# A change to a kernel

A Trainium2 kernel in raw Bass. Each change is traced through the code before it is run; then its result is given, and at the end why.

## The inputs

From the reference program:

~~~python
kernel_name = 'mk_gps_d1_gnn_r32_90b7ad'
~~~

The reference program's inputs, by name, type and shape:

~~~text
x: float32 [3125, 256]
src: int32 [50000]
dst: int32 [50000]
L0_gnn_W1: float32 [256, 512]
L0_gnn_b1: float32 [512]
L0_gnn_g1: float32 [512]
L0_gnn_bt1: float32 [512]
L0_gnn_W2: float32 [512, 256]
L0_gnn_b2: float32 [256]
L0_gnn_g2: float32 [256]
L0_gnn_bt2: float32 [256]
L0_gnn_eps_gin: float32 []
L0_mix_Wq: float32 [4, 256, 256]
L0_mix_Wk: float32 [4, 256, 256]
L0_mix_Wv: float32 [4, 256, 256]
L0_mix_Wo: float32 [4, 256, 256]
L0_mix_bo: float32 [4, 256]
L0_mix_ln1_g: float32 [4, 256]
L0_mix_ln1_b: float32 [4, 256]
L0_mix_W1: float32 [4, 256, 1024]
L0_mix_b1: float32 [4, 1024]
L0_mix_W2: float32 [4, 1024, 256]
L0_mix_b2: float32 [4, 256]
L0_mix_ln2_g: float32 [4, 256]
L0_mix_ln2_b: float32 [4, 256]
L0_ffn_router_w: float32 [8, 256]
L0_ffn_w1: float32 [8, 256, 256]
L0_ffn_b1: float32 [8, 256]
L0_ffn_w2: float32 [8, 256, 256]
L0_ffn_b2: float32 [8, 256]
~~~

## The kernel

This version passes the check below. Parts that the changes do not touch are left out, as marked.

~~~python
from contextlib import ExitStack
import concourse.bass as bass
from concourse import mybir
F32 = mybir.dt.float32
F16 = mybir.dt.float16
I32 = mybir.dt.int32
U32 = mybir.dt.uint32
ALU = mybir.AluOpType
ACT = mybir.ActivationFunctionType
AX = mybir.AxisListType.X
ds = bass.ds
N, D, L, E = 3125, 256, 4, 8
P = 128
TT = 125
TG = 5
GT = TT * TG
NG = N // GT
NT = N // TT
KC = D // P
FF = 4 * D
FC = FF // P
# ... lines 22 to 31 left out
GF = 2 * D
GC = GF // P
W_UP = 64.0
# ... lines 35 to 37 left out
PAIRS = ((0, 250), (250, 250), (500, 125))
# ... lines 39 to 43 left out
def build(nc, a, stop=""):
    ctx = ExitStack()
    with ctx:
# ... lines 47 to 50 left out
        X = sb("X", [TT, NT * D], F32)
        Z = sb("Z", [TT, (NT + 1) * D], F32)
        ft32 = sb("FT", [P, KC * N], F32)[:, :]
        FT = ft32.bitcast(F16).rearrange("p (s c n) -> p s c n", s=2, c=KC)
        KV = sb("KV", [P, 12800], F32)
        WAs = sb("WAs", [P, 2, WA], F16)
        wb32 = sb("WBs", [P, WB], F32)[:, :]
        hid32 = sb("HID", [P, FC * GT], F32)[:, :]
        WBs = wb32.bitcast(F16).rearrange("p (s n) -> p s n", s=2)
        HID = hid32.bitcast(F16).rearrange("p (s c n) -> p s c n", s=2, c=FC)
        H1 = sb("H1", [TT, TG, D], F32)
        QS = sb("QS", [TT, TG, D], F32)
# ... lines 63 to 70 left out
        IDF = sb("IDF", [P, P], F32)
# ... lines 72 to 82 left out
        CTXA = hid32[:, 3500:3500 + KC * P].rearrange("p (c n) -> p c n", c=KC)
        CTXM = hid32[:, 3200:3200 + KC * P].rearrange("p (c n) -> p c n", c=KC)
        CTX = hid32[:, 4000:4000 + KC * P].bitcast(F16).rearrange("p (s c n) -> p s c n", s=2, c=KC)
        M = sb("M", [P, 2, KC, D], F16)
        KR = KV[:, 0:KC * N].rearrange("p (c n) -> p c n", c=KC)
        V = KV[:TT, KC * N:KC * N + NT * D].bitcast(F16).rearrange("p (s n) -> p s n", s=2)
        KE = hid32[:, 0:KC * GT].rearrange("p (c n) -> p c n", c=KC)
        KT = hid32[:TT, KC * GT:KC * GT + 2 * TG * P].bitcast(F16).rearrange(
            "p (s m j c) -> p s m j c", s=2, m=KC, j=TG)
        XIN = QS
        DSTI, DSTF = KV[:TT, 0:ER].bitcast(I32), KV[:TT, ER:2 * ER]
        JUNK = KV[:TT, 2 * ER:2 * ER + NT * ER].rearrange("p (t n) -> p t n", t=NT)
        ONES = hid32[:, 2800:2800 + P]
        CNT = sb("CNT", [TT, NT + 1], F32)
        SEG = sb("SEG", [P, NT + 1], F32)
        GRI = sb("GRI", [P, NT], I32)
        GRF = hid32[:, 2400:2400 + 5 * (NT + 1)].rearrange("p (k t) -> p k t", k=5)
        KIDI = sb("KIDI", [P, 2], I32)
        KIDX = sb("KIDX", [P, 2, 2], F32)
        GMK = hid32[:, 2600:2600 + 4 * NT].rearrange("p (h k t) -> p h k t", h=2, k=2)
# ... lines 103 to 106 left out
        IOTI = hid32[:, 0:TT].bitcast(I32)
        SELF = hid32[:2 * L, 200:200 + L * TT].rearrange("p (l c) -> p l c", l=L)
        BSF = hid32[:2 * L, 800:800 + 2 * D]
        BSR = hid32[:2 * L, 1400:1400 + 2 * D]
        BSH = hid32[:2 * L, 2000:2000 + D].bitcast(F16)
        EVEN = hid32[:2 * L, 2300:2302]
        IOTA = sb("IOTA", [P, TT], F16)
        IDXR = sb("IDXR", [P, RING, 4], I32)
        LOC = sb("LOC", [P, RING, 2], F32)
        OH = sb("OH", [P, RING, 2, TT], F16)
        GAT = KV[:, 0:RING * 2 * D].bitcast(F16).rearrange("p (r c n) -> p r c n", r=RING, c=2)
# ... lines 118 to 125 stand in the diff
        ID64 = sb("ID64", [TT, TT], F16)
        MWC = 8195
        MWS = MWC // NG
        MW = KV[:, 0:MWC].bitcast(F16).rearrange("p (s n) -> p s n", s=2)
        STM = wb32[:, KC * GF:KC * GF + MWS]
        RW = sb("RW", [P, 2, KC * E], F16)
        RWF = wb32[:, 3600:3600 + 2 * KC * E].rearrange("p (s n) -> p s n", s=2)
        EB1 = sb("EB1", [P, E * KC], F32)
        EB2 = wb32[:E, 3300:3300 + D]
        LG = Z[:, 0:NT * E].rearrange("p (t e) -> p t e", e=E)
        RT = Z[:, NT * E:9 * NT * E].rearrange("p (k t e) -> p k t e", k=8, e=E)
        RM = Z[:, 2000:2000 + 6 * NT].rearrange("p (k t) -> p k t", k=6)
        R8 = sb("R8", [TT, E], F32)
        R8I = sb("R8I", [TT, E], I32)
        CB = Z[:, 9 * NT * E:10 * NT * E].rearrange("p (t e) -> p t e", e=E)
# ... lines 141 to 146 stand in the diff
        KTP = [b.rearrange("p b c -> p (b c)")[:TT, :TG * P].rearrange("p (j c) -> p j c", j=TG)
               for b in (FFP[:, 0:2, :], PT[:, :, :])]
        class Unit:
            def __init__(self, k):
                self.ST = sb(f"ST{k}", [TT, TG, 6], F32)
                self.MV = sb(f"MV{k}", [TT, TG, 2], F32)
                self.VE = sb(f"VE{k}", [TT, TG], F32)
                self.RS = sb(f"RS{k}", [TT, TG], F32)
                self.MR = sb(f"MR{k}", [TT, TG], F32)
                self.stats = sem(f"ln{k}_stats")
                self.moments = sem(f"ln{k}_moments")
                self.scales = sem(f"ln{k}_scales")
                self.h = sem(f"ln{k}_h")
                self.turned = sem(f"ln{k}_turned")
                self.hi = sem(f"ln{k}_hi")
                self.lo = sem(f"ln{k}_lo")
        UX, U1, U2, U3 = Unit("x"), Unit("1"), Unit("2"), Unit("3")
        names = """list_step bn_step x_loaded x_used xn_hl_hi xn_hl_lo xn_stored z_init consts consts0 prm0_loaded prm_loaded wa_loaded wa_used wa_split wb_loaded wb_used wb_split k_mm k_evac k_max v_hi q_max qv_mm qv_evac q_exp q_sum q_rinv q_norm q_turned q_hi q_lo kmax_all k_bias ke ke_turned kt_hi kt_lo ctx_zero ctx_mm ctx_acc ctx_lo m_mm m_lo ao_mm ao_evac f1_mm g_hi g_lo f2_mm f2_evac eps_ready out_stored xhl_free held dst_loaded cnt cnt_mm g_list list_ready consts1 bias_step oh_loc oh_done agg_mm agg_add gw_loaded zs z_turned zt t_mm t_evac t_stat bn_mv bn_b xhl_loaded xhl_used th_relu th_hi th_lo y_mm y_evac y_stat r_relu r_turned x1 x_in_loaded x_in_used x_plus mw_loaded mw_used mw_split rw_lo x_tok log_mm log rt comb cbg cb_turned ct cb_mm cb_add e1_mm eg_hi eg_lo e2_mm e_out""".split()
        S = {n: sem(n) for n in names}
# ... lines 166 to 171 stand in the diff
        def xt(t):
            return X[:, ds(t * D, D)]
        def ft(part, k, off, w):
            return FT[:, part, k, ds(off, w)]
        @block.sync
        def _(sp):
            sp.dma_start(X[:, 0:TG * D].rearrange("p (j d) -> p j d", j=TG),
                         a["x"][0:GT, :].rearrange("(j p) d -> p j d", j=TG)).then_inc(S["x_loaded"], 16)
# ... lines 180 to 182 left out
            sp.dma_start(BSF, a["bias"]).then_inc(S["prm0_loaded"], 16)
            sp.sem_inc(S["xhl_free"], 1)
            def load_x(g):
                sp.dma_start(X[:, ds(g * (TG * D), TG * D)].rearrange("p (j d) -> p j d", j=TG),
# ... lines 187 to 192 left out
            def store_xn(g):
                sp.wait_ge(S["xn_hl_lo"], g + 1)
                sp.dma_start(a["xn_hl"].rearrange("(g j p) d -> g p j d", g=NG, j=TG)[ds(g, 1)]
                             .rearrange("a p j d -> p (a j) d"), XHL).then_inc(S["xn_stored"], 16)
                sp.wait_ge(S["xn_stored"], 16 * g + 16)
                sp.sem_inc(S["xhl_free"], 1)
# ... lines 199 to 213 left out
            with sp.Fori(0, L) as l:
                sp.wait_ge(U1.lo, 15 * l + 13)
# ... lines 216 to 230 left out
            sp.wait_ge(S["f2_evac"], L * NG * TG + 1)
            sp.dma_start(GW1, a["gw1"]).then_inc(S["gw_loaded"], 16)
            sp.dma_start(GPR[:, :], a["gprm"]).then_inc(S["gw_loaded"], 16)
            sp.dma_start(RWF[:, 0, :], a["rw"]).then_inc(S["gw_loaded"], 16)
            sp.dma_start(EB1[:, :], a["eb1"]).then_inc(S["gw_loaded"], 16)
            sp.dma_start(EB2, a["eb2"]).then_inc(S["gw_loaded"], 16)
            with sp.Fori(0, NG) as g:
# ... lines 238 to 247 stand in the diff
            with sp.Fori(0, NG) as g:
                sp.wait_ge(S["e_out"], g * (E * TG) + E * TG + 1)
                sp.dma_start(a["out"].rearrange("(g j p) d -> g p j d", g=NG, j=TG)[ds(g, 1)].rearrange("a p j d -> p (a j) d"),
                             X[:, ds(g * (TG * D), TG * D)].rearrange("p (j d) -> p j d", j=TG))\
                    .then_inc(S["out_stored"], 16)
            sp.wait_ge(S["out_stored"], 16 * NG)
        @block.gpsimd
        def _(pool):
            pool.sem_inc(S["wa_used"], 1)
            pool.sem_inc(S["wb_used"], 1)
            pool.sem_inc(S["q_norm"], 1)
            pool.sem_inc(S["x_tok"], 1)
            pool.memset(EXPO[:, :], -0.5).then_inc(S["consts0"], 1)
            pool.memset(IDF[:, :], 0.0).then_inc(S["consts0"], 1)
            pool.memset(MASK[:, :], 1.0).then_inc(S["consts0"], 1)
            pool.memset(SELF, W_UP).then_inc(S["consts0"], 1)
            pool.iota(KIDI[:, :], pattern=[[P, 2]], base=0, channel_multiplier=1).then_inc(S["consts0"], 1)
            pool.iota(IOTI, pattern=[[1, TT]], base=0, channel_multiplier=0).then_inc(S["consts0"], 1)
            pool.iota(R8I[:, :], pattern=[[-1, E]], base=E, channel_multiplier=0).then_inc(S["consts0"], 1)
            pool.wait_ge(S["consts0"], 7)
            pool.affine_select(out=IDF[:, :], in_=IDF[:, :], compare_op=ALU.not_equal, fill=1.0, base=0,
# ... lines 269 to 272 left out
            pool.affine_select(out=SELF, in_=SELF, compare_op=ALU.is_ge, fill=0.0, base=0,
                               pattern=[[-2, L], [0, TT]], channel_multiplier=1).then_inc(S["consts0"], 1)
            pool.wait_ge(S["consts0"], 10)
            pool.affine_select(out=SELF, in_=SELF, compare_op=ALU.is_ge, fill=0.0, base=1,
                               pattern=[[2, L], [0, TT]], channel_multiplier=-1).then_inc(S["consts1"], 1)
            hold(pool, S["consts1"], 1)
# ... lines 279 to 284 left out
            pool.memset(Z[:, NT * D:(NT + 1) * D], 0.0).then_inc(S["consts"], 1)
            pool.memset(ONES, 1.0).then_inc(S["consts"], 1)
            pool.memset(CNT[:, 0:1], 0.0).then_inc(S["consts"], 1)
            pool.memset(CNT[:, NT:NT + 1], float(ER)).then_inc(S["consts"], 1)
            pool.tensor_scalar(ID64[:, :], IDF[:TT, :TT], W_UP, 0.0, ALU.mult, ALU.add).then_inc(S["consts"], 1)
            def rstd(U, u):
                hold(pool, U.moments, (u + 1) * TG)
                pool.tensor_scalar(U.VE[:, :], U.MV[:, :, 1], 1.0, EPS, ALU.mult, ALU.add).then_inc(U.scales, 1)
                pool.wait_ge(U.scales, 3 * u + 1)
                pool.tensor_tensor(U.RS[:, :], U.VE[:, :], EXPO[:TT, 0:TG], ALU.pow).then_inc(U.scales, 1)
                pool.wait_ge(U.scales, 3 * u + 2)
                pool.tensor_tensor(U.MR[:, :], U.MV[:, :, 0], U.RS[:, :], ALU.mult).then_inc(U.scales, 1)
            def split_a(i, g):
                hold(pool, S["wa_split"], 3 * i + 1)
                pool.tensor_scalar(STA[:, :], STA[:, :], W_UP, 0.0, ALU.mult, ALU.add).then_inc(S["wa_split"], 1)
# ... lines 300 to 329 left out
            with pool.Fori(0, L) as l:
# ... lines 331 to 340 left out
                hold(pool, S["ke"], (l + 1) * NG * KC)
                gathers(l * NG, range(0, 6))
                rstd(U2, l * NG)
                gathers(l * NG, range(6, RING))
                with pool.Fori(0, NG - 1) as g:
                    n = l * NG + g
                    gathers(n + 1, range(0, 9))
                    rstd(U2, n + 1)
                    gathers(n + 1, range(9, RING))
                    rstd(U1, n + NG)
                    split_a(n + NG, g)
                split_a(l * NG + 2 * NG - 1, NG - 1)
                rstd(U1, l * NG + 2 * NG - 1)
            def bn_scales(i, chunks, g0, b0):
                pool.wait_ge(S["bn_mv"], (GC, GC + KC)[i])
                pool.tensor_scalar(BVE[:, 0, :chunks], BMV[:, :chunks, 1], 1.0, EPS, ALU.mult, ALU.add).then_inc(S["bn_step"], 1)
                pool.wait_ge(S["bn_step"], 4 * i + 1)
                pool.tensor_tensor(BVE[:, 1, :chunks], BVE[:, 0, :chunks], EXPO[:, :chunks], ALU.pow).then_inc(S["bn_step"], 1)
                pool.wait_ge(S["bn_step"], 4 * i + 2)
                pool.tensor_tensor(BVE[:, 2, :chunks], BVE[:, 1, :chunks], GPR[:, g0:g0 + chunks], ALU.mult).then_inc(S["bn_step"], 1)
                pool.wait_ge(S["bn_step"], 4 * i + 3)
                pool.tensor_tensor(BVE[:, 0, :chunks], BVE[:, 2, :chunks], BMV[:, :chunks, 0], ALU.mult).then_inc(S["bn_step"], 1)
                pool.wait_ge(S["bn_step"], 4 * i + 4)
                pool.tensor_tensor(BVE[:, 3, :chunks], GPR[:, b0:b0 + chunks], BVE[:, 0, :chunks], ALU.subtract).then_inc(S["bn_b"], 1)
            pool.wait_ge(S["gw_loaded"], 80)
            pool.tensor_scalar(RWF[:, 1, :], RWF[:, 0, :], W_UP, 0.0, ALU.mult, ALU.add).then_inc(S["rw_lo"], 1)
            pool.wait_ge(S["rw_lo"], 1)
            pool.tensor_copy(RW[:, 0, :], RWF[:, 1, :]).then_inc(S["rw_lo"], 1)
            pool.wait_ge(S["rw_lo"], 2)
            pool.tensor_tensor(RW[:, 1, :], RWF[:, 1, :], RW[:, 0, :], ALU.subtract).then_inc(S["rw_lo"], 1)
            hold(pool, U1.h, (L + 1) * NT)
            pool.sem_inc(S["x_in_used"], 1)
            with pool.Fori(0, NG) as g:
                xg = X[:, ds(g * TG * D, TG * D)].rearrange("p (j d) -> p j d", j=TG)
                pool.wait_ge(S["x_in_loaded"], 16 * g + 16)
                pool.tensor_tensor(xg, xg, XIN[:, :, :], ALU.add).then_inc(S["x_plus"], 1)
                hold(pool, S["x_plus"], g + 1)
# ... lines 378 to 391 stand in the diff
            pe.sem_inc(S["q_turned"], 1)
            pe.sem_inc(S["ke_turned"], 2)
            pe.sem_inc(S["ctx_mm"], 2)
            for c in ("y_mm", "cb_mm"):
                pe.sem_inc(S[c], 1)
            pe.sem_inc(S["r_turned"], 1)
            pe.sem_inc(S["z_turned"], 1)
            pe.sem_inc(S["agg_mm"], RING)
            for U in (U1, U2, U3):
                pe.sem_inc(U.turned, 1)
            def turn(U, u, H, free, pairs=(0, 1, 2)):
                for i in pairs:
                    off, w = PAIRS[i]
# ... lines 405 to 407 left out
                    for t in range(w // TT):
                        for c in range(KC):
                            last = pe.transpose(PT[:, i % 2, c * 250 + t * TT:c * 250 + (t + 1) * TT],
                                                H[:, 2 * i + t, c * P:(c + 1) * P], IDF[:TT, :TT])
                    last.then_inc(U.turned, 1)
            def mm3(out, lhs, rhs, chunks, more=False):
                for k in range(chunks):
                    for s, (x, y) in enumerate(PASSES):
                        last = pe.matmul(out, lhs(x, k), rhs(y, k), start=(k == 0 and s == 0),
                                         stop=(not more and k == chunks - 1 and s == len(PASSES) - 1))
                return last
            pe.wait_ge(S["consts"], 10)
            pe.wait_ge(S["cnt"], NT - 1)
            pe.matmul(TM[:, 0, 0:NT + 1], ONES[:TT], CNT[:, :], start=True, stop=True).then_inc(S["cnt_mm"], 1)
            pe.wait_ge(S["g_list"], 6)
            pe.matmul(TM[:, 1, :], ONES, DIAG.rearrange("p w h n -> p (w h n)"), start=True, stop=True).then_inc(S["cnt_mm"], 1)
            pe.wait_ge(S["list_ready"], 3)
            with pe.Fori(0, NG - 1) as g:
                turn(U1, g, H1, {0: (U1.lo, g * 3 + 1), 2: (U1.lo, g * 3 + 2)})
            def bias(out, l, w):
                return pe.matmul(out, SEL[:, ds(l, 1), :].rearrange("p a c -> p (a c)"), BIAS[:, w * D:(w + 1) * D],
                                 start=False, stop=True)
            def k_product(l, g, n):
                pe.wait_ge(U1.lo, 3 * n + 4)
                pe.wait_ge(S["k_evac"], 4 * n + 1)
                for m in range(KC):
                    for p, (off, w) in enumerate(PARTS):
                        mm3(FFP[:, 2 * m + p, :w],
                            lambda x, k: WAs[:, x, K0 + k * D + m * P:K0 + k * D + (m + 1) * P],
                            lambda y, k: ft(y, k, g * GT + off, w), KC).then_inc(S["k_mm"], 1)
            def qv_product(l, g, n, tiles=range(TG)):
                for j in tiles:
                    if j != 1:
                        pe.wait_ge(S["qv_evac"], n * TG + 1 + (j - 1 if j else 0))
                    mm3(TM[:TT, j % 2, :], lambda x, k: ft(x, k, g * GT + j * TT, TT),
                        lambda y, k: WAs[:, y, QV0 + k * 2 * D:QV0 + (k + 1) * 2 * D], KC).then_inc(S["qv_mm"], 1)
            def turn_q(n, pairs=(0, 1, 2)):
                for i in pairs:
# ... lines 446 to 449 left out
                    for t in range(w // TT):
                        for c in range(KC):
                            last = pe.transpose(PT[:, i % 2, c * 250 + t * TT:c * 250 + (t + 1) * TT],
# ... lines 453 to 466 left out
            def aggregate(n, u, free):
                pe.wait_ge(S["oh_done"], n * RING + 2 * u + 2)
                pe.wait_ge(*free)
                for h in range(2):
                    r = 2 * u + h
                    pe.wait_ge(gathered[u], 64 * n + 64)
                    for c in range(2):
                        for s in range(2):
                            last = pe.matmul(TM[:TT, u % 2, h * D:(h + 1) * D], OH[:, r, c, :], GAT[:, r, c, s * D:(s + 1) * D],
# ... lines 476 to 518 left out
            with pe.Fori(0, L) as l:
# ... lines 520 to 528 left out
                with pe.Fori(1, NG) as g:
                    n = l * NG + g
                    k_product(l, g, n)
                    pe.wait_ge(U1.lo, 3 * (l * NG + NG) + 1)
# ... lines 533 to 536 left out
                def turn_k(g, m):
# ... lines 538 to 540 left out
                    for j in range(TG):
                        last = pe.transpose(KTP[m][:, j, :], KE[:, m, j * TT:(j + 1) * TT], IDF[:, :])
                    last.then_inc(S["ke_turned"], 1)
                def context(g, m):
# ... lines 545 to 547 left out
                    for j in range(TG):
                        for s, (x, y) in enumerate(PASSES):
                            last = pe.matmul(TM[:, m, :P], V[:, x, ds(g * (TG * D) + (j * D + m * P), P)],
                                             KT[:, y, m, j, :], start=(j == 0 and s == 0),
                                             stop=(j == TG - 1 and s == 2))
                    last.then_inc(S["ctx_mm"], 1)
# ... lines 554 to 565 left out
                for m in range(KC):
                    for s, (x, y) in enumerate(PASSES):
                        last = pe.matmul(FFP[:, 0, m * D:(m + 1) * D], CTX[:, x, m, :],
                                         WAs[:, y, WO0 + m * D:WO0 + (m + 1) * D], start=(s == 0), stop=(s == 2))
                last.then_inc(S["m_mm"], 1)
                pe.wait_ge(S["m_lo"], 6 * l + 6)
                pe.wait_ge(S["wb_split"], 3 * (l * NG + NG))
                n0 = l * NG
                attention_out(l, 0, n0, (S["ctx_acc"], (n0 + NG) * KC + 1), (S["ctx_acc"], (n0 + NG) * KC + 2))
                turn(U2, n0, H2, {0: (U1.lo, 3 * (n0 + NG) + 1), 2: (U2.lo, 3 * n0 + 2)})
                step(l, 0, n0, (S["ao_evac"], (n0 + 1) * TG + 1), False, True)
                with pe.Fori(1, NG - 1) as g:
                    n = l * NG + g
                    step(l, g, n, (S["f2_evac"], n * TG + 1), True, True)
# ... lines 580 to 586 stand in the diff
                    for t in range(w // TT):
                        for c in range(KC):
# ... lines 589 to 638 stand in the diff
                for j in range(TG):
                    last = pe.transpose(PT[:E, j // 4, (j % 4) * TT:(j % 4 + 1) * TT], CBG[:, j * E:(j + 1) * E], IDF[:TT, :TT])
                last.then_inc(S["cb_turned"], 1)
            def combine_b2(g):
                pe.wait_ge(S["ct"], 2 * g + 3)
                for j in range(TG):
                    if j == 0:
                        pe.wait_ge(S["e_out"], g * (E * TG) + 1)
                    if j > 1:
                        pe.wait_ge(S["cb_add"], g * TG + j)
                    pe.matmul(TM[:TT, j % 2, :D], CT[:, j * TT:(j + 1) * TT], EB2, start=True, stop=True)\
                        .then_inc(S["cb_mm"], 1)
                hold(pe, S["cb_add"], (g + 1) * TG + 1)
            def e1(g, e, m):
                pe.wait_ge(S["eg_lo"], 4 * (g * E + e) + 2 * m + 2)
                for p, (off, w) in enumerate(PARTS):
                    mm3(FFP[:, 2 * m + p, :w],
                        lambda s, k: MW[:, s, ds(e * (4 * D) + (k * D + m * P), P)],
                        lambda s, k: ft(s, k, g * GT + off, w), KC).then_inc(S["e1_mm"], 1)
            def e2(g, e, q, tiles):
                x = g * E + e
                for j in tiles:
# ... lines 661 to 664 left out
                    mm3(TM[:TT, j % 2, :D], lambda s, k: HID[:, s, 2 * q + k, j * TT:(j + 1) * TT],
                        lambda s, k: MW[:, s, ds(e * (4 * D) + (2 * D + k * D), D)], KC).then_inc(S["e2_mm"], 1)
# ... lines 667 to 673 left out
            def expert_group(g, last):
# ... lines 675 to 682 left out
            pe.wait_ge(S["mw_used"], NG + 1)
            pe.wait_ge(S["log"], NG + 1)
# ... lines 685 to 691 left out
        def _(act):
# ... lines 693 to 698 left out
            def ln_hi(U, u, g, scale, bias, pairs=(0, 1, 2)):
                for i in pairs:
                    off, w = PAIRS[i]
                    act.wait_ge(U.turned, 3 * u + i + 2)
                    for c in range(KC):
                        ps = PT[:, i % 2, c * 250:c * 250 + w]
                        act.activation(ft(0, c, g * GT + off, w), ps, ACT.Identity,
                                       bias=bias[:, c:c + 1], scale=scale[:, c:c + 1]).then_inc(U.hi, 1)
                        act.activation(ps, ps, ACT.Identity,
                                       bias=bias[:, c:c + 1], scale=scale[:, c:c + 1]).then_inc(U.hi, 1)
# ... lines 709 to 757 left out
            def gelu(n):
                for m in range(FC):
                    for p, (off, w) in enumerate(PARTS):
                        ps = FFP[:, 2 * (m % 2) + p, :w]
                        act.wait_ge(S["f1_mm"], 16 * n + 2 * m + p + 1)
                        act.activation(HID[:, 0, m, off:off + w], ps, ACT.Gelu, bias=PRM[:, 8 + m:9 + m],
                                       scale=1 / W_UP).then_inc(S["g_hi"], 1)
                        act.activation(ps, ps, ACT.Gelu, bias=PRM[:, 8 + m:9 + m],
                                       scale=1 / W_UP).then_inc(S["g_hi"], 1)
            with act.Fori(0, L) as l:
# ... lines 768 to 772 left out
                def k_exp(g, m):
                    act.wait_ge(S["ke_turned"], (l * NG + g) * KC + m + 1)
                    act.activation(KE[:, m, :], KR[:, m, ds(g * GT, GT)], ACT.Exp, bias=NKB[:, m:m + 1],
                                   scale=SCALE / W_UP, accum_out=KSUM[:, m, ds(g, 1)]).then_inc(S["ke"], 1)
                def kt_hi(g, m):
# ... lines 778 to 780 left out
                    act.activation(KT[:, 0, m, :, :], KTP[m], ACT.Copy, scale=K_UP).then_inc(S["kt_hi"], 1)
# ... lines 782 to 795 left out
                hold(act, S["m_mm"], l + 1)
# ... lines 797 to 805 left out
                    split_hi_a(n + NG, g)
                gelu(n0 + NG - 1)
                ln_hi(U1, n0 + 2 * NG - 2, NG - 2, PRM[:, 0:2], PRM[:, 2:4])
                split_hi_a(n0 + 2 * NG - 1, NG - 1)
            act.sem_inc(S["zt"], 1)
            act.sem_inc(S["t_evac"], 4)
# ... lines 812 to 857 stand in the diff
                act.wait_ge(S["cb_turned"], g + 1)
                act.wait_ge(S["cb_mm"], g * TG + 1)
                act.activation(CT[:, 0:4 * TT], PT[:E, 0, 0:4 * TT], ACT.Copy).then_inc(S["ct"], 1)
                act.activation(CT[:, 4 * TT:GT], PT[:E, 1, 0:TT], ACT.Copy).then_inc(S["ct"], 1)
            def expert_gelu(g, e, q):
                x = g * E + e
                for m in range(KC):
                    for p, (off, w) in enumerate(PARTS):
                        ps = FFP[:, 2 * m + p, :w]
                        hold(act, S["e1_mm"], 4 * x + 2 * m + p + 1)
                        act.activation(HID[:, 0, 2 * q + m, off:off + w], ps, ACT.Gelu,
                                       bias=EB1[:, ds(e * KC + m, 1)], scale=1 / W_UP).then_inc(S["eg_hi"], 1)
                        act.activation(ps, ps, ACT.Gelu, bias=EB1[:, ds(e * KC + m, 1)],
                                       scale=1 / W_UP).then_inc(S["eg_hi"], 1)
            def expert_group(g, last):
                with act.Fori(0, E // 2 - 1) as h:
                    expert_gelu(g, h * 2 + 1, 1)
                    expert_gelu(g, h * 2 + 2, 0)
                if not last:
                    combine_up(g + 1)
                expert_gelu(g, E - 1, 1)
                if not last:
# ... lines 880 to 886 left out
        def _(v):
            for s, c in (("x_used", 1), ("qv_evac", 1), ("q_lo", 1), ("kt_lo", 2), ("ctx_acc", 2), ("ao_evac", 1),
                         ("f2_evac", 1), ("g_lo", 1)):
                v.sem_inc(S[s], c)
            v.sem_inc(U1.lo, 1)
            v.sem_inc(U2.lo, 1)
            v.sem_inc(U3.lo, 1)
            v.sem_inc(S["oh_loc"], RING)
            v.sem_inc(S["agg_add"], 1)
            for c in ("x1", "log", "cb_add", "e_out", "mw_used"):
                v.sem_inc(S[c], 1)
            v.sem_inc(S["eg_lo"], 4)
            def stats(U, u, src):
                for j in range(TG):
                    v.bn_stats(U.ST[:, j, :], src(j)).then_inc(U.stats, 1)
                hold(v, U.stats, u * TG + TG)
                for j in range(TG):
                    v.bn_aggr(U.MV[:, j, :], U.ST[:, j, :]).then_inc(U.moments, 1)
            def norm(U, u, src, dst):
                v.wait_ge(U.scales, 3 * u + 3)
                for j in range(TG):
                    v.tensor_scalar(dst(j), src(j), U.RS[:, j:j + 1], U.MR[:, j:j + 1], ALU.mult,
                                    ALU.subtract).then_inc(U.h, 1)
# ... lines 910 to 916 left out
            tile_of = lambda g: lambda j: X[:, ds(g * (TG * D) + j * D, D)]
            def first_norms(g, before, after):
# ... lines 919 to 927 left out
                for j in range(TG):
                    v.wait_ge(S["xn_hl_hi"], g * TG + j + 1)
                    last = v.tensor_tensor(XHL[:, j, D:2 * D], tile_of(g)(j), XHL[:, j, 0:D], ALU.subtract)
# ... lines 931 to 1003 left out
            def one_hot(n, u):
# ... lines 1005 to 1009 left out
                for r in (2 * u, 2 * u + 1):
                    v.wait_ge(S["oh_loc"], (n + 1) * RING + r + 1)
                    for c in range(2):
                        last = v.tensor_scalar(OH[:, r, c, :], IOTA[:, :], LOC[:, r, c:c + 1], None, ALU.is_equal)
# ... lines 1014 to 1132 left out
            with v.Fori(0, L) as l:
# ... lines 1134 to 1147 left out
                def ctx_add(g, m):
# ... lines 1149 to 1151 left out
                    v.tensor_tensor(CTXA[:, m, :], TM[:, m, :P], CTXA[:, m, :], ALU.add).then_inc(S["ctx_acc"], 1)
# ... lines 1153 to 1163 left out
                v.tensor_reduce(RKS[:, 0, :], KSUM[:, :, :], AX, ALU.add).then_inc(S["m_lo"], 1)
# ... lines 1165 to 1168 left out
                v.scalar_tensor_tensor(CTXM[:, :, :], CTXA[:, :, :], C_DOWN, MASK[:, :].unsqueeze(1).to_broadcast([P, KC, P]),
                                       ALU.mult, ALU.mult).then_inc(S["ctx_lo"], 1)
# ... lines 1171 to 1173 left out
                v.tensor_tensor(CTX[:, 1, :, :], CTXM[:, :, :], CTX[:, 0, :, :], ALU.subtract).then_inc(S["ctx_lo"], 1)
                v.wait_ge(S["m_mm"], l + 1)
                for m in range(KC):
                    v.tensor_scalar(M[:, 0, m, :], FFP[:, 0, m * D:(m + 1) * D], RKS[:, 1, m:m + 1], None, ALU.mult)\
                        .then_inc(S["m_lo"], 1)
                for m in range(KC):
                    v.wait_ge(S["m_lo"], 6 * l + 3 + m)
                    v.scalar_tensor_tensor(M[:, 1, m, :], FFP[:, 0, m * D:(m + 1) * D], RKS[:, 1, m:m + 1],
                                           M[:, 0, m, :], ALU.mult, ALU.subtract).then_inc(S["m_lo"], 1)
# ... lines 1183 to 1190 left out
                for u in range(NPAIR):
                    one_hot(n0, u)
                step(0, n0, False, True)
                with v.Fori(1, NG - 1) as g:
                    step(g, l * NG + g, True, True)
                n4 = n0 + NG - 1
                step(NG - 1, n4, True, False)
# ... lines 1198 to 1258 stand in the diff
            v.wait_ge(S["log"], NG + 1)
            v.tensor_reduce(RM[:, 0, :], LG[:, :, :], AX, ALU.max).then_inc(S["rt"], 1)
            v.wait_ge(S["rt"], 1)
            v.tensor_tensor(wide(0), LG[:, :, :], per(0), ALU.subtract).then_inc(S["rt"], 1)
            v.wait_ge(S["rt"], 3)
            v.tensor_reduce(RM[:, 1, :], wide(1), AX, ALU.add).then_inc(S["rt"], 1)
            v.wait_ge(S["rt"], 4)
            v.reciprocal(RM[:, 2, :], RM[:, 1, :]).then_inc(S["rt"], 1)
            v.wait_ge(S["rt"], 5)
            v.tensor_tensor(wide(2), wide(1), per(2), ALU.mult).then_inc(S["rt"], 1)
            n = 6
            src = 2
            for k in range(2):
# ... lines 1272 to 1276 left out
                v.tensor_tensor(wide(4), wide(3), r8, ALU.mult).then_inc(S["rt"], 1)
# ... lines 1278 to 1282 left out
                if k == 0:
                    v.wait_ge(S["rt"], n)
                    v.scalar_tensor_tensor(wide(7), wide(5), -2.0, wide(2), ALU.mult, ALU.add).then_inc(S["rt"], 1)
# ... lines 1286 to 1288 left out
            v.tensor_tensor(RM[:, 0, :], RM[:, 3, :], RM[:, 4, :], ALU.add).then_inc(S["rt"], 1)
            v.tensor_tensor(wide(0), wide(5), wide(6), ALU.add).then_inc(S["rt"], 1)
            v.wait_ge(S["rt"], n + 2)
            v.tensor_scalar(RM[:, 1, :], RM[:, 0, :], 1e-12, None, ALU.max).then_inc(S["rt"], 1)
            v.tensor_tensor(wide(1), wide(0), wide(2), ALU.mult).then_inc(S["rt"], 1)
# ... lines 1294 to 1296 left out
            v.tensor_tensor(wide(3), wide(1), per(2), ALU.mult).then_inc(S["rt"], 1)
            v.wait_ge(S["rt"], n + 6)
            v.tensor_scalar(CB[:, :, :], wide(3), 1 / W_UP, None, ALU.mult).then_inc(S["comb"], 1)
# ... lines 1300 to 1303 left out
            def expert_lo(g, e, q, m, p):
                off, w = PARTS[p]
                v.wait_ge(S["eg_hi"], 8 * (g * E + e) + 4 * m + 2 * p + 2)
                v.tensor_tensor(HID[:, 1, 2 * q + m, off:off + w], FFP[:, 2 * m + p, :w],
                                HID[:, 0, 2 * q + m, off:off + w], ALU.subtract).then_inc(S["eg_lo"], 1)
# ... lines 1309 to 1316 left out
            def expert_step(g, e, following, q):
                lo = lambda m, p: expert_lo(*following, q, m, p) if following else None
# ... lines 1319 to 1350 left out
def kernel(**inputs):
# ... lines 1352 to 1389 left out
    aps = {k: nc.dram_tensor(f"in_{k}", w.shape, mybir.dt.from_np(w.dtype), kind="ExternalInput").ap()
           for k, w in data.items()}
    aps["xn_hl"] = nc.dram_tensor("xn_hl", [N, 2 * D], F16).ap()
    aps["out"] = nc.dram_tensor("out_0", [N, D], F32, kind="ExternalOutput").ap()
# ... lines 1394 to 1397 left out
~~~

## The check

Each version is built for the chip and then run in the instruction-level simulator with its race detector on. The run must end, and the outputs must be finite and agree with the reference within bounds. A version can fail by a data race, a semaphore race, a deadlock, NaN or inf, wrong values, a read of memory that it has not written, or a refusal by the build. The simulator fills memory that was never written with NaN and refuses most reads of bytes that still belong to an earlier tile. The race detector takes semaphore waits and drains, with what follows from them, as order. Queue order serves between TensorE's matmuls and transposes, except in the row-tile case below; on another engine it does not order a compute instruction's write after an earlier compute instruction's read, whatever the distance. It also counts as data races, when nothing orders them, two engines on one PSUM bank and 32-partition quadrant, reads included; two matmuls from different row tiles of one tiling mode into one bank and quadrant; and two Pool instructions in which different Q7 cores both read or both write the same 16 partitions, the cores being counted from each operand's start partition. A wait on an engine's compute instruction covers its earlier compute instructions. Most reads of SBUF or PSUM bytes last written under another tensor's name are refused, padding included.

## Change 1, to the kernel above

~~~diff
--- before.py
+++ after.py
@@ -118,8 +118,8 @@
         GPR = sb("GPR", [P, 3 * GC + 3 * KC], F32)
         GW1 = wb32[:, 0:KC * GF]
         TH = KV[:, 0:GC * N].rearrange("p (c n) -> p c n", c=GC)
-        ZT = hid32[:, 0:KC * GT].rearrange("p (c n) -> p c n", c=KC)
-        Y = ft32.rearrange("p (c n) -> p c n", c=KC)
+        ZT = hid32[:, 0:2 * KC * GT].rearrange("p (u c n) -> p u c n", u=2, c=KC)
+        Y = TH[:, GC - KC:, :]
         BST = wb32[:, 3640:3640 + GC * 12 * NG].rearrange("p (c n) -> p c n", c=GC)
         BMV = sb("BMV", [P, GC, 2], F32)
         BVE = sb("BVE", [P, 4, GC], F32)
@@ -141,6 +141,7 @@
         CBG = wb32[:TT, 3560:3560 + TG * E]
         CT = wb32[:E, 2670:2670 + GT]
         XHL = QN[:, :, :].bitcast(F16)
+        XHL2 = (XHL, QS[:, :, :].bitcast(F16))
         FFP = ctx.enter_context(nc.psum_tensor("FFP", [P, 4, 512], F32))
         PT = ctx.enter_context(nc.psum_tensor("PT", [P, 2, 512], F32))
         TM = ctx.enter_context(nc.psum_tensor("TM", [P, 2, 512], F32))
@@ -166,6 +167,11 @@
         idx_loaded = [sem(f"idx_loaded{u}") for u in range(NPAIR)]
         gathered = [sem(f"gathered{u}") for u in range(NPAIR)]
         block = ctx.enter_context(nc.Block())
+        def by_twos(engine, body):
+            with engine.Fori(0, NG // 2) as i:
+                for u in range(2):
+                    body(2 * i + u, u, False)
+            body(NG - 1, (NG - 1) % 2, True)
         def hold(engine, semaphore, value):
             engine.wait_ge(semaphore, value)
             engine.sem_inc(S["held"], 1)
@@ -238,10 +244,14 @@
                 sp.wait_ge(S["x_in_used"], g + 1)
                 sp.dma_start(XIN[:, :, :], a["x"].rearrange("(g j p) d -> g p j d", g=NG, j=TG)[ds(g, 1)]
                              .rearrange("a p j d -> p (a j) d")).then_inc(S["x_in_loaded"], 16)
-            with sp.Fori(0, NG) as g:
+            sp.wait_ge(S["x_plus"], NG)
+            def load_xn(g, u):
                 sp.wait_ge(S["xhl_used"], g + 1)
-                sp.dma_start(XHL, a["xn_hl"].rearrange("(g j p) d -> g p j d", g=NG, j=TG)[ds(g, 1)]
+                sp.wait_ge(S["xhl_loaded"], 16 * g + 16)
+                sp.dma_start(XHL2[u], a["xn_hl"].rearrange("(g j p) d -> g p j d", g=NG, j=TG)[ds(g, 1)]
                              .rearrange("a p j d -> p (a j) d")).then_inc(S["xhl_loaded"], 16)
+            sp.sem_inc(S["xhl_loaded"], 16)
+            by_twos(sp, lambda g, u, last: load_xn(g, u))
             with sp.Fori(0, NG) as g:
                 sp.wait_ge(S["mw_used"], g + 1)
                 sp.dma_start(STM, a["mw"][:, ds(g, 1), :].rearrange("p a c -> p (a c)")).then_inc(S["mw_loaded"], 16)
@@ -378,14 +388,14 @@
                 pool.sem_inc(S["x_in_used"], 1)
             bn_scales(0, GC, GC, 2 * GC)
             bn_scales(1, KC, 3 * GC + KC, 3 * GC + 2 * KC)
-            rstd(U3, 0)
             def add_tokens(g):
                 xg = X[:, ds(g * TG * D, TG * D)].rearrange("p (j d) -> p j d", j=TG)
                 pool.wait_ge(U3.h, (g + 1) * TG)
                 pool.tensor_tensor(xg, xg, H1[:, :, :], ALU.add).then_inc(S["x_tok"], 1)
-            with pool.Fori(0, NG - 1) as g:
-                add_tokens(g)
-                rstd(U3, g + 1)
+            rstd(U3, 0)
+            with pool.Fori(1, NG) as g:
+                add_tokens(g - 1)
+                rstd(U3, g)
             add_tokens(NG - 1)
         @block.tensor
         def _(pe):
@@ -580,7 +590,7 @@
                 n4 = n0 + NG - 1
                 step(l, NG - 1, n4, (S["f2_evac"], n4 * TG + 1), True, False)
             pe.wait_ge(S["gw_loaded"], 80)
-            with pe.Fori(0, NG) as g:
+            def turn_z(g):
                 for i, (off, w) in enumerate(PAIRS):
                     pe.wait_ge(S["zs"], g + 1)
                     pe.wait_ge(S["zt"], 3 * g + 1 + (1 if i == 2 else 0))
@@ -589,50 +599,64 @@
                             last = pe.transpose(PT[:, i % 2, c * 250 + t * TT:c * 250 + (t + 1) * TT],
                                                 H1[:, 2 * i + t, c * P:(c + 1) * P], IDF[:TT, :TT])
                     last.then_inc(S["z_turned"], 1)
+            def gnn1(g, u, last_group):
                 pe.wait_ge(S["zt"], 3 * g + 4)
                 for m in range(GC):
                     for p, (off, w) in enumerate(PARTS):
                         pe.wait_ge(S["t_evac"], 8 * g + 2 * m + p + 1)
                         for k in range(KC):
                             last = pe.matmul(FFP[:, 2 * (m % 2) + p, :w], GW1[:, k * GF + m * P:k * GF + (m + 1) * P],
-                                             ZT[:, k, off:off + w], start=(k == 0), stop=(k == KC - 1))
+                                             ZT[:, u, k, off:off + w], start=(k == 0), stop=(k == KC - 1))
                         last.then_inc(S["t_mm"], 1)
-            pe.wait_ge(S["wa_split"], 3 * (L + 1) * NG)
-            with pe.Fori(0, NG) as g:
+                    if m == 1 and not last_group:
+                        turn_z(g + 1)
+            def gnn2(g, u, last_group):
                 pe.wait_ge(S["th_lo"], g * GC + GC)
-                pe.wait_ge(S["xhl_loaded"], 16 * g + 16)
+                pe.wait_ge(S["xhl_loaded"], 16 * g + 32)
                 for m in range(KC):
                     for p, (off, w) in enumerate(PARTS):
                         pe.wait_ge(S["y_evac"], 4 * g + 2 * m + p + 1)
                         out = FFP[:, 2 * m + p, :w]
                         for k in range(GC):
                             for s, (x, y) in enumerate(PASSES):
-                                pe.matmul(out, WAs[:, x, k * D + m * P:k * D + (m + 1) * P], HID[:, y, k, off:off + w],
+                                pe.matmul(out, WAs[:, x, k * D + m * P:k * D + (m + 1) * P],
+                                          HID[:, y, GC * u + k, off:off + w],
                                           start=(k == 0 and s == 0), stop=False, skip_group_check=True)
                         tiles = range(off // TT, (off + w) // TT)
                         for j in tiles:
                             for s in range(2):
                                 last = pe.matmul(FFP[:, 2 * m + p, j * TT - off:(j + 1) * TT - off],
-                                                 XHL[:, j, s * D + m * P:s * D + (m + 1) * P], ID64[:, :],
+                                                 XHL2[u][:, j, s * D + m * P:s * D + (m + 1) * P], ID64[:, :],
                                                  start=False, stop=(j == tiles[-1] and s == 1), skip_group_check=True)
                         last.then_inc(S["y_mm"], 1)
-            with pe.Fori(0, NG) as g:
+            turn_z(0)
+            by_twos(pe, gnn1)
+            pe.wait_ge(S["wa_split"], 3 * (L + 1) * NG)
+            by_twos(pe, gnn2)
+            def turn_r(g, u):
                 pe.wait_ge(S["r_relu"], KC * (g + 1))
                 for j in range(TG):
                     if j != 1:
                         pe.wait_ge(S["x1"], g * TG + (j if j else 1))
                     for c in range(KC):
-                        last = pe.transpose(TM[:TT, j % 2, c * P:(c + 1) * P], ZT[:, c, j * TT:(j + 1) * TT], IDF[:, :])
+                        last = pe.transpose(TM[:TT, j % 2, c * P:(c + 1) * P], ZT[:, u, c, j * TT:(j + 1) * TT], IDF[:, :])
                     last.then_inc(S["r_turned"], 1)
-            pe.wait_ge(S["rw_lo"], 3)
-            with pe.Fori(0, NG) as g:
+            def logits(g):
                 turn(U3, g, H1, {0: (U3.lo, 3 * g + 1), 2: (U3.lo, 3 * g + 2)})
                 pe.wait_ge(U3.lo, 3 * g + 4)
                 pe.wait_ge(S["log"], g + 1)
                 for j in range(TG):
-                    last = mm3(TM[:TT, 0, j * E:(j + 1) * E], lambda x, k: ft(x, k, g * GT + j * TT, TT),
+                    last = mm3(FFP[:TT, 0, j * E:(j + 1) * E], lambda x, k: ft(x, k, g * GT + j * TT, TT),
                                lambda y, k: RW[:, y, k * E:(k + 1) * E], KC)
                 last.then_inc(S["log_mm"], 1)
+            pe.wait_ge(S["rw_lo"], 3)
+            pe.wait_ge(S["y_evac"], 4 * NG + 4)
+            turn_r(0, 0)
+            with pe.Fori(0, (NG - 1) // 2) as i:
+                for u in range(2):
+                    turn_r(2 * i + u + 1, 1 - u)
+                    logits(2 * i + u)
+            logits(NG - 1)
             def turn_combine(g):
                 pe.wait_ge(S["cbg"], g + 1)
                 pe.wait_ge(S["ct"], 2 * g + 1)
@@ -812,46 +836,61 @@
             act.sem_inc(S["y_evac"], 4)
             act.sem_inc(S["ct"], 1)
             act.wait_ge(S["gw_loaded"], 80)
-            with act.Fori(0, NG) as g:
+            def zt_copy(g, u):
                 for i, (off, w) in enumerate(PAIRS):
                     act.wait_ge(S["z_turned"], 3 * g + i + 2)
-                    act.activation(ZT[:, :, off:off + w],
+                    act.activation(ZT[:, u, :, off:off + w],
                                    PT[:, i % 2, 0:500].rearrange("p (c w) -> p c w", c=KC)[:, :, :w],
                                    ACT.Copy).then_inc(S["zt"], 1)
+            def gnn1(g, u, last):
                 for m in range(GC):
                     for p, (off, w) in enumerate(PARTS):
                         act.wait_ge(S["t_mm"], 8 * g + 2 * m + p + 1)
                         act.activation(TH[:, m, ds(g * GT + off, w)], FFP[:, 2 * (m % 2) + p, :w], ACT.Identity,
                                        bias=GPR[:, m:m + 1]).then_inc(S["t_evac"], 1)
-            act.wait_ge(S["bn_b"], 1)
-            with act.Fori(0, NG) as g:
+                    if m == 1 and not last:
+                        zt_copy(g + 1, 1 - u)
+            def relu_hi(g, u):
                 for m in range(GC):
                     act.activation(TH[:, m, ds(g * GT, GT)], TH[:, m, ds(g * GT, GT)], ACT.Relu,
                                    bias=BVE[:, 3, m:m + 1], scale=BVE[:, 2, m:m + 1]).then_inc(S["th_relu"], 1)
-                hold(act, S["y_mm"], 4 * g + 1)
                 for m in range(GC):
                     hold(act, S["th_relu"], g * GC + m + 1)
-                    act.activation(HID[:, 0, m, :], TH[:, m, ds(g * GT, GT)], ACT.Copy).then_inc(S["th_hi"], 1)
+                    act.activation(HID[:, 0, GC * u + m, :], TH[:, m, ds(g * GT, GT)], ACT.Copy).then_inc(S["th_hi"], 1)
+            def gnn2(g, u, last):
+                if not last:
+                    relu_hi(g + 1, 1 - u)
                 for m in range(KC):
                     for p, (off, w) in enumerate(PARTS):
                         act.wait_ge(S["y_mm"], 4 * g + 2 * m + p + 2)
                         act.activation(Y[:, m, ds(g * GT + off, w)], FFP[:, 2 * m + p, :w], ACT.Identity,
                                        bias=GPR[:, 3 * GC + m:3 * GC + m + 1], scale=1 / W_UP).then_inc(S["y_evac"], 1)
+            zt_copy(0, 0)
+            by_twos(act, gnn1)
+            hold(act, S["bn_b"], 1)
+            relu_hi(0, 0)
+            by_twos(act, gnn2)
             act.wait_ge(S["bn_b"], 2)
             hold(act, S["th_lo"], NG * GC)
-            with act.Fori(0, NG) as g:
-                act.wait_ge(S["r_turned"], g * TG + 1)
+            def output(g, u):
                 for c in range(KC):
-                    act.activation(ZT[:, c, :], Y[:, c, ds(g * GT, GT)], ACT.Relu, bias=BVE[:, 3, c:c + 1],
+                    act.activation(ZT[:, u, c, :], Y[:, c, ds(g * GT, GT)], ACT.Relu, bias=BVE[:, 3, c:c + 1],
                                    scale=BVE[:, 2, c:c + 1]).then_inc(S["r_relu"], 1)
                 hold(act, S["mw_loaded"], 16 * g + 16)
                 act.activation(MW[:, 0, ds(g * MWS, MWS)], STM, ACT.Copy, scale=W_UP).then_inc(S["mw_split"], 1)
-            with act.Fori(0, NG) as g:
+            def tokens_hi(g):
                 for i, (off, w) in enumerate(PAIRS):
                     act.wait_ge(U3.turned, 3 * g + i + 2)
                     act.activation(FT[:, 0, :, ds(g * GT + off, w)],
                                    PT[:, i % 2, 0:500].rearrange("p (c w) -> p c w", c=KC)[:, :, :w],
                                    ACT.Copy).then_inc(U3.hi, 1)
+            output(0, 0)
+            with act.Fori(0, (NG - 1) // 2) as i:
+                for u in range(2):
+                    hold(act, S["r_turned"], (2 * i + u) * TG + 1)
+                    output(2 * i + u + 1, 1 - u)
+                    tokens_hi(2 * i + u)
+            tokens_hi(NG - 1)
             act.wait_ge(S["rt"], 2)
             act.activation(RT[:, 1, :, :], RT[:, 0, :, :], ACT.Exp).then_inc(S["rt"], 1)
             def combine_up(g):
@@ -1198,61 +1237,73 @@
                 normalise(U1, n4 + NG, NG - 1, H1)
             v.wait_ge(U1.h, (L + 1) * NT)
             hold(v, S["agg_add"], L * NG * RING + 1)
-            with v.Fori(0, NG) as g:
+            def z_copy(g):
                 v.wait_ge(S["z_turned"], 3 * g + 1)
                 v.tensor_copy(H1[:, :, :], Z[:, ds(g * (TG * D), TG * D)].rearrange("p (j d) -> p j d", j=TG)).then_inc(S["zs"], 1)
+            def gnn1(g, u, last):
+                if not last:
+                    z_copy(g + 1)
                 for m in range(GC):
                     for p, (off, w) in enumerate(PARTS):
                         hold(v, S["t_evac"], 8 * g + 2 * m + p + 5)
                         v.bn_stats(BST[:, m, ds(g * 12 + p * 6, 6)], TH[:, m, ds(g * GT + off, w)]).then_inc(S["t_stat"], 1)
-            v.wait_ge(S["t_stat"], NG * GC * 2)
-            for m in range(GC):
-                v.bn_aggr(BMV[:, m, :], BST[:, m, :]).then_inc(S["bn_mv"], 1)
-            hold(v, S["bn_b"], 1)
-            v.sem_inc(S["xhl_used"], 1)
-            with v.Fori(0, NG) as g:
+            def th_lo(g, u):
                 for m in range(GC):
                     v.wait_ge(S["th_hi"], g * GC + m + 1)
-                    v.tensor_tensor(HID[:, 1, m, :], TH[:, m, ds(g * GT, GT)], HID[:, 0, m, :], ALU.subtract)\
-                        .then_inc(S["th_lo"], 1)
+                    v.tensor_tensor(HID[:, 1, GC * u + m, :], TH[:, m, ds(g * GT, GT)], HID[:, 0, GC * u + m, :],
+                                    ALU.subtract).then_inc(S["th_lo"], 1)
+            def gnn2(g, u, last):
+                if not last:
+                    th_lo(g + 1, 1 - u)
                 for m in range(KC):
                     for p, (off, w) in enumerate(PARTS):
                         hold(v, S["y_evac"], 4 * g + 2 * m + p + 5)
                         v.bn_stats(BST[:, m, ds(g * 12 + p * 6, 6)], Y[:, m, ds(g * GT + off, w)]).then_inc(S["y_stat"], 1)
                 v.sem_inc(S["xhl_used"], 1)
+            z_copy(0)
+            by_twos(v, gnn1)
+            v.wait_ge(S["t_stat"], NG * GC * 2)
+            for m in range(GC):
+                v.bn_aggr(BMV[:, m, :], BST[:, m, :]).then_inc(S["bn_mv"], 1)
+            hold(v, S["bn_b"], 1)
+            v.sem_inc(S["xhl_used"], 2)
+            th_lo(0, 0)
+            by_twos(v, gnn2)
             v.wait_ge(S["y_stat"], NG * KC * 2)
             for m in range(KC):
                 v.bn_aggr(BMV[:, m, :], BST[:, m, :]).then_inc(S["bn_mv"], 1)
             hold(v, S["bn_mv"], GC + KC)
-            with v.Fori(0, NG) as g:
-                for j in range(TG):
-                    x = X[:, ds(g * (TG * D) + j * D, D)]
-                    if j == 0:
-                        v.wait_ge(S["x_plus"], g + 1)
-                    v.wait_ge(S["r_turned"], g * TG + j + 2)
-                    v.tensor_tensor(x, TM[:TT, j % 2, :D], x, ALU.add).then_inc(S["x1"], 1)
-                v.wait_ge(S["mw_split"], g + 1)
-                v.scalar_tensor_tensor(MW[:, 1, ds(g * MWS, MWS)], STM, W_UP, MW[:, 0, ds(g * MWS, MWS)], ALU.mult,
-                                       ALU.subtract).then_inc(S["mw_used"], 1)
-            hold(v, S["x1"], NT + 1)
-            def last_norm(g, after):
-                v.wait_ge(U3.turned, 3 * g + 1)
-                v.wait_ge(S["x_tok"], g + 1)
-                norm(U3, g, tile_of(g), lambda j: H1[:, j, :])
-                if after:
-                    stats(U3, g + 1, tile_of(g + 1))
-                for i, (off, w) in enumerate(PAIRS):
-                    v.wait_ge(U3.hi, 3 * g + i + 1)
-                    v.tensor_tensor(FT[:, 1, :, ds(g * GT + off, w)],
-                                    PT[:, i % 2, 0:500].rearrange("p (c w) -> p c w", c=KC)[:, :, :w],
-                                    FT[:, 0, :, ds(g * GT + off, w)], ALU.subtract).then_inc(U3.lo, 1)
-                v.wait_ge(S["log_mm"], g + 1)
-                v.tensor_scalar(LG[:, ds(g * TG, TG), :].rearrange("p t e -> p (t e)"), TM[:TT, 0, 0:TG * E], 1 / W_UP, None,
-                                ALU.mult).then_inc(S["log"], 1)
-            stats(U3, 0, tile_of(0))
-            with v.Fori(0, NG - 1) as g:
-                last_norm(g, True)
-            last_norm(NG - 1, False)
+            def last_norms(g, before, here):
+                if here:
+                    for j in range(TG):
+                        x = X[:, ds(g * (TG * D) + j * D, D)]
+                        if j == 0:
+                            v.wait_ge(S["x_plus"], NG)
+                        v.wait_ge(S["r_turned"], g * TG + j + 2)
+                        v.tensor_tensor(x, TM[:TT, j % 2, :D], x, ALU.add).then_inc(S["x1"], 1)
+                if before:
+                    v.wait_ge(U3.turned, 3 * (g - 1) + 1)
+                    v.wait_ge(S["x_tok"], g)
+                    norm(U3, g - 1, tile_of(g - 1), lambda j: H1[:, j, :])
+                if here:
+                    hold(v, S["x1"], (g + 1) * TG + 1)
+                    stats(U3, g, tile_of(g))
+                    v.wait_ge(S["mw_split"], g + 1)
+                    v.scalar_tensor_tensor(MW[:, 1, ds(g * MWS, MWS)], STM, W_UP, MW[:, 0, ds(g * MWS, MWS)], ALU.mult,
+                                           ALU.subtract).then_inc(S["mw_used"], 1)
+                if before:
+                    for i, (off, w) in enumerate(PAIRS):
+                        v.wait_ge(U3.hi, 3 * (g - 1) + i + 1)
+                        v.tensor_tensor(FT[:, 1, :, ds((g - 1) * GT + off, w)],
+                                        PT[:, i % 2, 0:500].rearrange("p (c w) -> p c w", c=KC)[:, :, :w],
+                                        FT[:, 0, :, ds((g - 1) * GT + off, w)], ALU.subtract).then_inc(U3.lo, 1)
+                    v.wait_ge(S["log_mm"], g)
+                    v.tensor_scalar(LG[:, ds((g - 1) * TG, TG), :].rearrange("p t e -> p (t e)"), FFP[:TT, 0, 0:TG * E],
+                                    1 / W_UP, None, ALU.mult).then_inc(S["log"], 1)
+            last_norms(0, False, True)
+            with v.Fori(1, NG) as g:
+                last_norms(g, True, True)
+            last_norms(NG, True, False)
             wide = lambda k: RT[:, k, :, :]
             per = lambda k: RM[:, k, :].unsqueeze(2).to_broadcast([TT, NT, E])
             r8 = R8[:, :].unsqueeze(1).to_broadcast([TT, NT, E])
~~~

### Trace

1. The hunks, in order.
- Names: `ZT` gets two slots (floats 0:2500 of HID); `Y` becomes chunks 2 and 3 of `TH` in KV.
- `XHL2` pairs QN and QS. `by_twos` runs groups 0..3 in a loop and group 4 alone.
- sync: wait `x_plus` NG, a seed of 16 on `xhl_loaded`, loads into alternating buffers.
- gpsimd: token loop reindexed to 1..4.
- tensor: `turn_z(g+1)` sits inside `gnn1(g)`; HID and XHL use slot u; `turn_r` runs one group ahead of `logits`, which moves from TM bank 0 to FFP bank 0.
- scalar: `zt_copy`, `relu_hi` and `output` run one group ahead, and `tokens_hi` joins the output loop.
- vector: `z_copy` and `th_lo` run ahead; adds, norms, the MW low half and logits merge in `last_norms`.

2. Sizes and parity. N=3125 and GT=625 give NG=5, GC=4, KC=2, FC=8. ZT needs 2·2·625=2500 floats of HID's 5000. TH is 12500 of KV's 12800. HID index `GC * u + m` reaches 7, inside FC. `by_twos` gives (0,0),(1,1),(2,0),(3,1), then (4,0). A call at (3,1) prepares (4,0), so slots agree. The last phase runs k=0..3 with `turn_r(k+1)` and `logits(k)`, then `logits(4)`; every group appears once. No SBUF is allocated.

3. Does gnn1 deadlock or reuse ZT and PT early? `zt` is seeded 1, so group g leaves 3g+4. `turn_z(g+1)` waits `zs` g+2 and `zt` 3g+4, then 3g+5 for i=2, which is the copy that frees PT bank 0. `z_copy(g+1)` waits `z_turned` 3g+4, so H1 is free. The scalar engine evacuates m=0,1, then copies z, then m=2,3. Tensor passes m=0,1, then turns z, then waits `t_evac` 8g+5, already supplied by m=0 on top of the seed 4. Slot 1-u was read by group g-1, and scalar has passed `t_mm` 8(g-1)+8. No cycle appears.

4. XHL loads. The seed makes `xhl_loaded` 16. Load g waits 16g+16 and ends at 16g+32, which is what PE awaits in `pe.wait_ge(S["xhl_loaded"], 16 * g + 32)`. Only one load is in flight, so partial counts cannot meet a wait. The Trainium skill (DMA: Bandwidth & Descriptors) also says to dedicate a DMA semaphore and have it at 0 at first DMA use. Here it is 16, and another increment shares it; both counts are multiples of 16 and the seed is issued by the queue that then waits for it. The arithmetic is ordered, but whether a builder check objects is not shown; a small doubt remains.

5. Reuse of QN and QS. `xhl_used` is seeded 2 after `bn_b`. Load 2 waits 3, given after vector's `y_evac` 8 in group 0, which implies that group's `y_mm`. Load 4 waits 5, after group 2. QS was XIN: `sp.wait_ge(S["x_plus"], NG)` means all five Pool reads have ended. Both f16 views stay under the tensor that is written.

6. Can Y destroy TH? Y(g) covers TH(g) chunks 2 and 3. Scalar writes it after `y_mm`, PE issued that after `th_lo` 4g+4, and `th_lo` follows `th_hi`. All TH(g) reads on both engines are therefore complete. `relu_hi(g+1)` works on other columns. The first batch statistics read TH before `bn_b`.

7. HID slots. `relu_hi(g+1, 1-u)` overwrites what PE read for g-1. The removed hold on `y_mm` 4g+1 has its substitute: scalar's `gnn2(g-1)` ended on `y_mm` 4(g-1)+5, which is 4g+1. Vector's low write follows `th_hi`, so it inherits that. For the prologue, `bn_b` 1 follows all `t_stat`, hence all ZT reads. PE's FFP waits remain: seed 4 plus the same bank's evacuation one group back.

8. Does MW overlap live Y? MW's high half is floats 0:4097.5. The low half for g spans 4097.5+819.5g. Y chunk 0 for group g starts at 6250+625g.
- MW low g=2 is 5736.5:6556 and touches Y(0).
- g=3 is 6556:7375.5 and touches Y(0) and Y(1).
- g=4 is 7375.5:8195 and touches Y(1), Y(2) and 8125:8195 of Y(3).

Vector writes these only after `v.wait_ge(S["mw_split"], g + 1)`, and scalar has then passed `output(g)`, which reads Y up to g. So no live Y is overwritten. The high half covers TH chunks 0 and 1, held by `th_lo` NG·GC. Tokens write FT, which Y no longer occupies.

9. The r turns. `output(k+1)` waits `r_turned` 5k+1. At k=0 this is the seed and slot 1 is free after `bn_b` 2; at k=1 it is 6, so `turn_r(0)` has finished with slot 0; at k=3 it is 16, so `turn_r(2)` is done. In TM, j=0 waits `x1` 5g+1 (the previous group wholly added), j=2 waits 5g+2, and so on; j=1 is covered by the first. Vector and PE never hold one TM bank together.

10. Logits in FFP bank 0. `pe.wait_ge(S["y_evac"], 4 * NG + 4)` is 24, the exact final count, so scalar has left FFP. `logits(g)` waits `log` g+1 before rewriting the bank vector read. The next phase has `pe.wait_ge(S["log"], NG + 1)`. The five j regions open one after another, so clearing bits, not data, harms no finished sum.

11. Liveness of the merged phase. Vector does group 0 adds, stats and MW 0. Scalar's `output(1)` needs `mw_loaded` 32, whose load needs `mw_used` 2, supplied there. PE's `turn_r(1)` then needs `r_relu` 4 and `x1` 6. Vector adds group 1, norms 0, takes stats 1, does MW 1 (`mw_split` 2 is ready), then lows and logits of 0. PE `logits(0)` follows `turn_r(1)` and feeds `tokens_hi(0)`. Middle trip: `output(3)` needs `mw_used` 4, given by MW 2 before lows 1; `turn_r(3)` needs `x1` 16 from adds of 2. Last: `logits(4)` needs norm 4, in `last_norms(NG, True, False)`. The order advances.

12. Norm state. `norm(g-1)` waits U3.turned 3g-2 and `x_tok` g, so H1 is free of PE and of Pool's group g-2 (seed 1 plus g-1 additions). Its scales wait implies Pool read MV before stats g rewrite it. Pool's `rstd(g)` follows `add_tokens(g-1)`, which waits U3.h 5g, so RS and MR are free. `hold(v, S["x1"], (g + 1) * TG + 1)` orders adds before stats. X(g-1) is changed by Pool only after its norm.

13. PT in that phase: scalar reads pair i, vector reads it after U3.hi, and pair 2 is turned into bank 0 only after U3.lo 3g+2. These engines are never on one bank at once.

14. No fault was found. The riskiest access is MW's low half over Y, closed by `v.wait_ge(S["mw_split"], g + 1)`; next is Y over TH, closed by the `th_lo` to `y_mm` chain. Some lines left out and the seeded DMA semaphore keep a little doubt. The forecast is a pass.

Verdict before the run: it passes the check (chance of passing: 87 in 100).

### Result

The version passed the check.

## Why change 1 passed

A near version failed with a data race:

~~~text
RaceCondition: Single-core race (core 0)
READ(FT) without proper synchronization with prior op WRITE(FT) which is Activation instruction #1807, but this READ is only synchronized with Activation instructions through #1806.
Prior Instruction I-7479 : ACT Activation out=[dt.float16@FT_set:R[Activation_tmp_7477][[12500, 128], [3125, 2], [1, 250]]] in=[dt.float32@PT_set+512:[[1024, 128], [1, 500]], 0, 1, 0] func=ActivationFunctionType.Copy  update:S[ln3_hi]++1
[cut]
~~~

From that version to this one:

~~~diff
--- before.py
+++ after.py
@@ -120,5 +120,5 @@
         TH = KV[:, 0:GC * N].rearrange("p (c n) -> p c n", c=GC)
         ZT = hid32[:, 0:2 * KC * GT].rearrange("p (u c n) -> p u c n", u=2, c=KC)
-        Y = ft32.rearrange("p (c n) -> p c n", c=KC)
+        Y = TH[:, GC - KC:, :]
         BST = wb32[:, 3640:3640 + GC * 12 * NG].rearrange("p (c n) -> p c n", c=GC)
         BMV = sb("BMV", [P, GC, 2], F32)
~~~

The tightest place is scalar's merged output loop, which runs `output(2 * i + u + 1, 1 - u)` and then `tokens_hi(2 * i + u)`. Token halves of group 0 are therefore written to FT before `output(2)` reads Y(2). `Y = TH[:, GC - KC:, :]` keeps this right: Y lies in KV, so the FT write hits nothing still needed.

In the near version Y was `ft32`. There, `tokens_hi(0)` pair 1 writes floats 125:250 and 1687.5:1812.5 of a partition, and Y(2) chunk 0 is 1250:1875. The message's prior write is a Copy from `PT_set+512`, 250 wide, updating `ln3_hi`, so it is pair 1. The READ is likely the Relu of `output(2)`. Its ordering through #1806 fits: scalar's wait for pair 2's turn implies `U3.lo` 2 and so pair 0's write, but not pair 1's. A wait alone would not have helped, because the Y values would already be overwritten.

The new home is safe too. Y over TH(g) follows `th_lo` and `y_mm`, and MW's low half waits `mw_split` g+1, after `output(g)`. The message asks that a read be synchronised with the earlier write; if the reader is that Relu, this holds even on one engine.

The trace in hindsight. The forecast was right. Step 8 decided it with "Tokens write FT, which Y no longer occupies", the very line that separates the two versions; steps 6 and 8 then cleared Y's new place against TH and MW. Step 14 named MW over Y as the riskiest access, while the near run failed at FT, which got only one sentence. The pass settles, for the simulator only, step 4's doubt about a check on the seeded `xhl_loaded`; the chip was not run. Step 14's "Some lines left out" was an open doubt that the pass also closes in the simulator.

To carry over. When two loops are merged so that one group's output is written before later groups' inputs are read, compute the byte ranges of every view sharing that buffer, in its own dtype and layout, across different group numbers.
